# A change to a kernel

A Trainium2 kernel in raw Bass. Each change is traced through the code before it is run; then its result is given, and at the end why.

## The inputs

From the reference program:

~~~python
kernel_name = 'mk_prb_d1_jaxref_r8_b80a78'
~~~

The reference program's inputs, by name, type and shape:

~~~text
L0_attn_x: float32 [2, 2048, 128]
L0_attn_W_spin: float32 [128, 128]
L0_attn_b_spin: float32 [128]
L0_attn_W_global: float32 [128, 128]
L0_attn_W_J: float32 [128, 128]
L0_attn_beta: float32 [1]
L0_ffn_Wg: float32 [16, 128]
L0_ffn_bg: float32 [16]
L0_ffn_Wgu: float32 [16, 128, 256]
L0_ffn_bgu: float32 [16, 256]
L0_ffn_Wd: float32 [16, 128, 128]
L0_ffn_bd: float32 [16, 128]
~~~

## The kernel

This version passes the check below. Parts that the changes do not touch are left out, as marked.

~~~python
from contextlib import ExitStack
import concourse.bass as bass
from concourse import mybir
F32 = mybir.dt.float32
F32R = mybir.dt.float32r
BF16 = mybir.dt.bfloat16
U32 = mybir.dt.uint32
I32 = mybir.dt.int32
ALU = mybir.AluOpType
ACT = mybir.ActivationFunctionType
AX = mybir.AxisListType
P = 128
EPS = 1e-5
LIMIT = 7.0
ALPHA = 1.702
def build(nc, x, W_spin, b_spin, W_global, W_J, beta, Wg, bg, Wgu, bgu, Wd, bd, out):
    NB, N, D = x.shape
    NE, _, F2 = Wgu.shape
    F = F2 // 2
    assert D == P and F == P and N == 2048 and NB == 2 and NE == 16
    TB = N // P
    NT = NB * TB
    CB = TB // 4
    NCH = NT // 4
    NSB = NCH
    STEPS = NSB * TB
    NSLOT_TILES = 2 * NT + NE
    NG = NSLOT_TILES // 4
    WC = F2 + D
    AC = D + NE
    SCALE = 1.0 / float(D) ** 0.5
    BIG = 3.0e38
    LAG = 2
    RING = 4
    MOE_AT = 5 * TB - 4
    x_v = x.rearrange("b (p t) d -> b p t d", p=P)
    out_v = out.rearrange("b (p t) d -> b p t d", p=P)
    slots_x = nc.dram_tensor("slots_x", [NSLOT_TILES * P, D], F32, kind="Internal").ap()
    slots_y = nc.dram_tensor("slots_y", [NSLOT_TILES * P, 2 * D], F32, kind="Internal").ap()
    b_d = nc.dram_tensor("b_d", [NE, 2 * D], F32, kind="Internal").ap()
    b_slots = nc.dram_tensor("b_slots", [2, NSLOT_TILES * D], F32, kind="Internal").ap()
    eid_d = nc.dram_tensor("eid_d", [NSLOT_TILES, 1], I32, kind="Internal").ap()
    slots_x_v = slots_x.rearrange("(s p) d -> p s d", p=P)
    slots_y_v = slots_y.rearrange("(s p) d -> p s d", p=P)
    with ExitStack() as ctx:
        def sb(name, shape, dt=F32):
            return ctx.enter_context(nc.sbuf_tensor(name, shape, dt))
        def over(*groups):
            for group in groups[:-1]:
                with ExitStack() as turn:
                    yield [turn.enter_context(nc.sbuf_tensor(*t)) for t in group]
            yield [sb(*t) for t in groups[-1]]
        def sem(name):
            return ctx.enter_context(nc.semaphore(name))
# ... lines 55 to 68 left out
        (_, w_f), (w2,) = over((("w_pad", [P, NE, WC], F32), ("w_f", [P, NE, WC], F32)), (("w2", [P, 2, NE, WC], F32R),))
# ... lines 70 to 76 left out
        th = sb("th", [P, 512])
        ident = sb("ident", [P, P])
        onesr = sb("onesr", [P, P], F32R)
        tri = sb("tri", [P, P], BF16)
# ... lines 81 to 85 left out
        AE = sb("AE", [P, NB, D + 2])
# ... lines 87 to 116 left out
        MASK = bufs[6].rearrange("p (e t) -> p e t", e=NE)
# ... lines 118 to 120 left out
        def slot_hl(k):
            return tuple(w[:, k].rearrange("p (a b) -> p a b", a=4) for w in (ph, pl))
        slotT = [slot_hl(0), slot_hl(1)]
        gatedT = [slot_hl(2), slot_hl(3)]
        PS = ctx.enter_context(nc.psum_tensor("PS", [P, 8, 512], F32))
        S = PS[:, 0:3]
        E = PS[:, 3]
        MX = PS[:, 4:6]
        O = PS[:, 6:8]
        T = MX
# ... lines 131 to 137 left out
        xn_ready = [sem(f"xn_ready{c}") for c in range(NCH)]
        folded, turned_w, w_out = sem("folded"), sem("turned_w"), sem("w_out")
        w_cut, bend_fill, bend_out = sem("w_cut"), sem("bend_fill"), sem("bend_out")
        h_fill, h_out, h_cut = sem("h_fill"), sem("h_out"), sem("h_cut")
# ... lines 142 to 168 left out
        TURN_AT = {1 + 2 * i: 4 + i for i in range(4)}
        SPIN_AT = {4 + h: [(1, h)] for h in range(8)}
        GLOBAL_AT = {12: 0, 14: 1}
        COUNT_AT = {16: 0, 17: 1}
        ROW_HI_AT = {32 + c: c for c in range(CB)}
        ROW_LO_AT = {44 + c: c for c in range(CB)}
        WEIGHT_HI_AT = {20 + 2 * n: n for n in range(NE)}
        WEIGHT_LO_AT = {**{28 + n: (n,) for n in range(4)}, **{40 + n: (n,) for n in range(4, 8)},
                        **{60 + n: (8 + 2 * n, 9 + 2 * n) for n in range(4)}}
        def field_at(i):
            k, r = divmod(i - 24, TB)
            return (k, r // 2) if k >= 0 and r in (0, 2) and k != 7 else None
        def query_at(i):
            if i in (4 * TB - 1, 4 * TB + 12):
                return 6 if i == 4 * TB - 1 else None
            return i // TB + 2 if i % TB == 12 and i // TB + 2 < NSB else None
# ... lines 185 to 203 left out
        def e_at(use):
            return O[:, 1] if use[0] == "S" and use[2] % 2 else E
        def e_before(use):
            n = e_no[use]
            odd = [use[0] == "S" and use[2] % 2 for use in e_order[:n + 1]]
            return max([m + 1 for m in range(n) if odd[m] == odd[n]], default=0)
        def mx_no(k, q):
            return k * 17 + q
        def maxima_at(j):
            return range(-(-4 * j // 3), -(-4 * (j + 1) // 3)) if j < 12 else ()
        def rows_fill(g):
            return g if isinstance(g, int) and g < 3 else 2 * g - 3
        def gated_fill(g):
            return g + NG if isinstance(g, int) and g >= NG - 3 else 2 * g + 4
        def bc(ap, shape, at):
            return ap.unsqueeze(at).broadcast_to(shape)
        def tiles4(ap):
            return ap.rearrange("p (a b) -> p a b", a=4)
# ... lines 222 to 225 left out
                def load_x(c):
                    b, t = c // CB, 4 * (c % CB)
                    sp.dma_start(xn[:, 4 * c:4 * c + 4], x_v[b][:, t:t + 4]).then_inc(ld_x[c], 16)
# ... lines 229 to 256 left out
                def tokens_in(k):
                    if k >= 2:
                        sp.wait_ge(x_added, k - 1)
                    sp.dma_start(xs[:, k % 2], x_v[k // CB][:, 4 * (k % CB):4 * (k % CB) + 4]).then_inc(ld_x[k], 16)
# ... lines 261 to 272 left out
                def bias_in(g, u):
                    if not (isinstance(g, int) and g < 2):
                        sp.wait_ge(y_done, 2 * g - 2)
                    sp.dma_start(wb[0:2, u].bitcast(F32), b_slots[:, bass.ds(512 * g, 512)]).then_inc(b_in[u], 16)
# ... lines 277 to 287 left out
                def rows_in(g, u):
                    sp.wait_ge(t_fill, rows_fill(g) + 1)
                    sp.dma_start(xy[:, u], slots_x_v[:, bass.ds(4 * g + 8, 4)]).then_inc(xg_in[u], 16)
                def results_out(g, u):
                    if isinstance(g, int) and g == NG:
                        sp.wait_ge(y_last, 2)
                    elif isinstance(g, int) and g == NG + 1:
                        sp.wait_ge(y_last, 3)
                        sp.wait_ge(y_ready, 2 * NG - 3)
                    else:
                        sp.wait_ge(y_ready, 2 * g - 2)
                    sp.dma_start(slots_y_v[:, bass.ds(4 * g - 8, 4)], yr[:, u]).then_inc(y_out[u], 16)
# ... lines 300 to 325 left out
        def _(pool):
            g = nc.gpsimd
            g.memset(ident[:], 0.0).then_inc(consts, 1)
            g.memset(epsc[:], EPS).then_inc(consts, 1)
            g.memset(bend[:, 0:1], 0.0).then_inc(consts, 1)
            pool.wait_ge(consts, 3)
            g.affine_select(out=ident[:], in_=ident[:], compare_op=ALU.not_equal, fill=1.0, base=0,
                            pattern=[[-1, P]], channel_multiplier=1).then_inc(consts, 1)
            g.memset(tri[:], 1.0).then_inc(consts, 1)
            pool.wait_ge(consts, 5)
            g.affine_select(out=tri[:], in_=tri[:], compare_op=ALU.is_gt, fill=0.0, base=0,
                            pattern=[[1, P]], channel_multiplier=-1).then_inc(consts, 1)
            g.memset(onesb[:], 1.0).then_inc(consts, 1)
            g.memset(onesr[:].bitcast(F32), 1.0).then_inc(consts, 1)
            g.iota(iot[:], [[1, NSLOT_TILES]], base=0, channel_multiplier=0).then_inc(consts, 1)
            g.memset(xs[:, 0], 0.0).then_inc(consts, 1)
            g.memset(nmz[:], 0.0).then_inc(consts, 1)
            g.memset(AE[:, :, D:D + 2], 0.0).then_inc(consts, 1)
            pool.wait_ge(consts, 12)
            g.memset(AE[0:1, :, D:D + 1], 1.0).then_inc(consts, 1)
            g.memset(nhalf[:], -0.5).then_inc(consts, 1)
            g.memset(wb[:].bitcast(F32), 0.0).then_inc(wb_clear, 1)
            g.iota(pidx[:], [[0, 1]], base=0, channel_multiplier=1).then_inc(route_consts, 1)
            def rows_hi(c):
                g.tensor_copy(rows[c // CB][:, 0, 4 * (c % CB):4 * (c % CB) + 4], xn[:, 4 * c:4 * c + 4]).then_inc(row_h[c // CB], 1)
            def rows_lo(c):
                b, t = c // CB, 4 * (c % CB)
                g.tensor_tensor(rows[b][:, 1, t:t + 4], xn[:, 4 * c:4 * c + 4], rows[b][:, 0, t:t + 4].bitcast(F32),
                                ALU.subtract).then_inc(row_l[b], 1)
            def rows_of(c):
                rows_hi(c)
                pool.wait_ge(row_h[0], c + 1)
                rows_lo(c)
            def scales(c):
                n, q = c - CB, slice(4 * c, 4 * c + 4)
                pool.wait_ge(dev_in, c + 1)
                g.tensor_scalar(mv[:, q, 1], mv[:, q, 1], EPS, None, ALU.add).then_inc(var_up, 1)
                g.tensor_scalar(mv[:, q, 0], mv[:, q, 0], -1.0, None, ALU.mult).then_inc(var_up, 1)
                pool.wait_ge(var_up, 2 * n + 2)
                g.tensor_tensor(rstd[:, q], mv[:, q, 1], nhalf[:], ALU.pow).then_inc(root, 1)
                pool.wait_ge(root, n + 1)
                g.tensor_tensor(shift[:, q], mv[:, q, 0], rstd[:, q], ALU.mult).then_inc(scale_ready, 1)
            for c in range(CB):
                pool.wait_ge(xn_ready[c], 1)
            pool.wait_ge(consts, 14)
            rows_of(0)
            rows_of(1)
            scales(4)
            rows_of(2)
            rows_of(3)
            def fold(k):
                q = slice(k * NE // 4, (k + 1) * NE // 4)
                g.tensor_tensor(w_f[:, q, 0:F2], w_f[:, q, 0:F2], wgu0[:, q], ALU.subtract).then_inc(wfold, 1)
            scales(5)
            pool.wait_ge(ld_e, 32)
            pool.wait_ge(ld_e0, 16)
            fold(0)
            fold(1)
            for c in range(6, NCH):
                scales(c)
                if c >= 6:
                    pool.wait_ge(scale_ready, c - CB + 1)
                    for t in range(4 * c, 4 * c + 4):
                        ins = g.tensor_scalar(xn[:, t, 1:D], xn[:, t, 1:D], rstd[:, t:t + 1], shift[:, t:t + 1], ALU.mult, ALU.add)
                    ins.then_inc(xn_ready[c], 1)
            pool.wait_ge(xn_ready[NCH - 1], 1)
            fold(2)
            fold(3)
            pool.wait_ge(wfold, 4)
            g.memset(MASK, 1.0).then_inc(route_consts, 1)
            g.tensor_scalar(rev, iot[:, 0:NE], -1.0, float(NE), ALU.mult, ALU.add).then_inc(route_consts, 1)
            g.tensor_scalar(j128, iot[:, 0:NT], float(P), None, ALU.mult).then_inc(route_consts, 1)
            pool.wait_ge(route_consts, 2)
            g.memset(MASK[:, :, 0:1], 0.0).then_inc(route_consts, 1)
            flat, half = [P, NE, NT], [P, TB, NE]
            oh3 = ohb.rearrange("p (t e) -> p t e", t=NT)
            for b in range(NB):
                tb = slice(b * TB, b * TB + TB)
                for c in range(2):
                    pool.wait_ge(route_dve, 3 * b + c + 1)
                    g.tensor_tensor(KEY[:, tb], KEY[:, tb], bc(rev, half, 1), ALU.mult).then_inc(route_pool, 1)
                if b:
                    pool.wait_ge(exp_dlt, 1)
                    g.tensor_scalar(mk[:, 7], mk[:, 5], 1.0, None, ALU.add).then_inc(share, 1)
                pool.wait_ge(route_dve, 3 * b + 3)
                g.tensor_tensor(oh3[:, tb], OH1[:, tb], OH2[:, tb], ALU.add).then_inc(oh_ready, 1)
            pool.wait_ge(share, 2)
            g.tensor_tensor(w12[:, 1], w12[:, 0], mk[:, 5], ALU.mult).then_inc(share, 1)
            INC_E, TOT_E = (w.rearrange("p (e t) -> p e t", e=NE) for w in (bufs[4], bufs[3]))
            pool.wait_ge(route_dve, 7)
            g.tensor_tensor(INC_E, INC_E, TOT_E, ALU.subtract).then_inc(route_pool, 1)
            pool.wait_ge(route_dve, 8)
            pool.wait_ge(route_pool, 5)
            g.tensor_tensor(INC_E, INC_E, bc(small[:, 4], flat, 2), ALU.add).then_inc(route_pool, 1)
            pool.wait_ge(route_dve, 9)
            g.tensor_tensor(KEY, OH1, RANK, ALU.mult).then_inc(route_pool, 1)
            g.tensor_tensor(TOT, OH2, RANK, ALU.mult).then_inc(route_pool, 1)
            pool.wait_ge(zeroed, 16)
            pool.wait_ge(s_hi, s_no["T", NCH - 1] + 1)
            for c in range(2):
                if c:
                    pool.wait_ge(eid_ready, 1)
                    pool.wait_ge(bd_kept, 16)
                    pool.indirect_dma_start(b_rows[:].rearrange("t s n -> t (s n)").bitcast(F32), None, b_d,
                                            bass.IndirectOffsetOnAxis(ap=eid_u[0:NSLOT_TILES], axis=0)).then_inc(b_found, 16)
                    pool.wait_ge(route_done, 1)
                    g.memset(rows[1][:, 0, :, 0:1].bitcast(F32), 1.0)
                    g.memset(rows[1][:, 1, :, 0:1].bitcast(F32), 0.0).then_inc(row_c, 1)
                pool.wait_ge(routed, c + 1)
                pool.wait_ge(share, 3)
                for q in range(4):
                    if c:
                        pool.wait_ge(scat[0][q], 16 * NT // 4)
                    part = slice(q * NT // 4, (q + 1) * NT // 4)
                    g.tensor_copy(xn[:, part, 0], w12[:, c, part]).then_inc(weights_in, 1)
                    pool.wait_ge(weights_in, 4 * c + q + 1)
                    for t in range(part.start, part.stop):
                        pool.indirect_dma_start(slots_x, bass.IndirectOffsetOnAxis(ap=posu[:, c, t:t + 1], axis=0),
                                                xn[:, t], None).then_inc(scat[c][0 if c else q], 16)
            def weights_out(n):
                u = n % 2
                pool.wait_ge(xg_in[u], 16 * (n // 2 + 1))
                g.tensor_copy(w_slot[:, n], xy[:, u, :, 0]).then_inc(w_kept, 1)
                pool.wait_ge(w_kept, n + 1)
                g.memset(xy[:, u, :, 0], 1.0).then_inc(ones_in, 1)
            weights_out(0)
            weights_out(1)
            for n in range(NG):
                u = n % 2
                if n + 2 < NG:
                    weights_out(n + 2)
                pool.wait_ge(up_ready, n + 1)
                pool.wait_ge(gate_ready, n + 1)
                g.tensor_tensor(gu_sb[:, u, 1], gu_sb[:, u, 1], gu_sb[:, u, 0], ALU.mult).then_inc(au_ready, 1)
            pool.wait_ge(y_out[0], 16 * (NG // 2))
            pool.wait_ge(y_out[1], 16 * (NG // 2))
            for k in range(NSB):
                for c in range(2):
                    if c and k >= 2:
                        pool.wait_ge(both_added, k - 1)
                    if c == 0 and k >= 4:
                        pool.wait_ge(stored[k - 4], 16)
                    for t in range(4):
                        pool.indirect_dma_start((made[:, k % 4], gy[:, k % 2])[c][:, t], None, slots_y,
                                                bass.IndirectOffsetOnAxis(ap=posu[:, c, 4 * k + t:4 * k + t + 1], axis=0)
                                                ).then_inc(gat[k] if k < 7 else (gat_last, gat_half[t // 2])[c], 16)
        @block.tensor
        def _(pe):
            mm, turn = nc.tensor.matmul, nc.tensor.transpose
            def three(o, ah, al, bh, bl, start=True, stop=True):
                mm(o, ah, bh, start=start, stop=False)
                mm(o, ah, bl, start=False, stop=False)
                return mm(o, al, bh, start=False, stop=stop)
            def s_bank(*use):
                n = s_no[use]
                if n >= 3:
                    pe.wait_ge(s_lo, n - 2)
                return S[:, n % 3]
            def e_bank(*use):
                if e_before(use):
                    pe.wait_ge(e_free, e_before(use))
                return e_at(use)
            def mx_bank(k, q):
                n = mx_no(k, q)
                if n >= 2:
                    before, use = divmod(n - 2, 17)
                    if use == 16:
                        pe.wait_ge(cr_done, before + 1)
                    else:
                        pe.wait_ge(mx_free, 16 * before + use + 1)
                return MX[:, n % 2]
            pe.wait_ge(consts, 4)
            pe.wait_ge(folded, 2)
            pe.wait_ge(ld_g, 48)
            pe.wait_ge(ld_w, 48)
            turn(O[:, 0, 0:P], spinT[:], ident[:])
            turn(O[:, 0, P:P + NE], wg_f[:], ident[0:NE, 0:NE])
            turn(O[:, 0, 2 * P:3 * P], w3_st[:, 2], ident[:]).then_inc(turned_w, 1)
            mm(O[:, 1, 0:P], w3_st[:, 1], spinT[:], start=True, stop=True).then_inc(bend_fill, 1)
            def turn_tokens(c):
                o = s_bank("T", c)
                pe.wait_ge(xn_ready[c], 1)
                for a in range(4):
                    m = turn(o[:, a * P:(a + 1) * P], xn[:, 4 * c + a], ident[:])
                m.then_inc(s_fill, 1)
            def queries(k):
                o = s_bank("G", k)
                b, c = k // CB, k % CB
                pe.wait_ge(s_lo, s_no["T", k] + 1)
                xh, xl = (xT[b][:, a, 512 * c:512 * c + 512] for a in range(2))
                three(o, Hh[:], Hl[:], xh, xl).then_inc(s_fill, 1)
            def maxima(k, q, a, c):
                o = mx_bank(k, q)
                if q == 0:
                    pe.wait_ge(s_hi, s_no["G", k] + 1)
                mm(o, gq[:, k % 3, 0, a * P:(a + 1) * P], xT[k // CB][:, 0, 512 * c:512 * c + 512],
                   start=True, stop=True).then_inc(mx_fill, 1)
            def shift_row(k):
                o = mx_bank(k, 16)
                pe.wait_ge(nmz_ready, k + 1)
                for a in range(4):
                    m = turn(o[:, a * P:(a + 1) * P], nmz[:, a], ident[:])
                m.then_inc(mx_fill, 1)
            def idle_products(n):
                for _ in range(n):
                    mm(O[:, 1, P:2 * P], ident[:], ident[:], start=True, stop=True)
            turn_tokens(0)
            pe.wait_ge(bend_out, 1)
            pe.wait_ge(w_out, 1)
            mm(O[:, 1, P:2 * P], spinT[:], bend[:], start=True, stop=True)
            mm(O[:, 1, 2 * P:3 * P], spinT[:], wglT[:], start=True, stop=True).then_inc(h_fill, 1)
            turn_tokens(1)
            pe.wait_ge(h_cut, 1)
            idle_products(3)
            turn_tokens(2)
            idle_products(3)
            queries(0)
            turn_tokens(3)
            def spins_and_logits(b, h):
                o = e_bank("S", b, h)
                pe.wait_ge(s_lo, s_no["T", CB * b + h // 2] + 1)
                for a in range(2):
                    t = 2 * h + a
                    tok = slice(t * P, (t + 1) * P)
                    m = three(o[:, a * AC:(a + 1) * AC], xT[b][:, 0, tok], xT[b][:, 1, tok], RGh[:], RGl[:])
                m.then_inc(e_fill, 1)
            pe.wait_ge(w_cut, 1)
            for c in range(CB):
                pe.wait_ge(s_hi, s_no["T", c] + 1)
                if c == 2:
                    queries(1)
                for a in range(4):
                    maxima(0, 4 * c + a, a, c)
                    if a % 2:
                        spins_and_logits(0, 2 * c + a // 2)
            pe.wait_ge(consts, 13)
            shift_row(0)
            def turn_slots(u, bank, count):
                pe.wait_ge(ones_in, count)
                for a in range(4):
                    m = turn(T[:, bank, a * P:(a + 1) * P], xy[:, u, a], ident[:])
                m.then_inc(t_fill, 1)
            def score(i):
                k, j = divmod(i, TB)
                b = k // CB
                o = s_bank("X", i)
                if MOE_AT <= i < MOE_AT + 3:
                    pe.wait_ge(up_ready, NG if s_no["X", i] % 3 == 2 else NG - 1)
                if j == 0:
                    pe.wait_ge(cr_done, k + 1)
                    if b and k == CB:
                        pe.wait_ge(s_lo, s_no["T", NCH - 1] + 1)
                three(o, xT[b][:, 0, j * P:(j + 1) * P], xT[b][:, 1, j * P:(j + 1) * P],
                      gq[:, k % 3, 0], gq[:, k % 3, 1]).then_inc(s_fill, 1)
            def values(i):
                k, j = divmod(i, TB)
                b = k // CB
                if j == 0 and k >= 2:
                    pe.wait_ge(o_kept, k - 1)
                if i == MOE_AT:
                    pe.wait_ge(y_last, 3)
                if i == 5 * TB:
                    pe.wait_ge(y_ready, 2 * NG - 3)
                if k == 0 and j % 4 == 0:
                    pe.wait_ge(row_l[0], j // 4 + 1)
                if k == CB and j == 0:
                    pe.wait_ge(row_l[1], CB)
                    pe.wait_ge(row_c, 1)
                pe.wait_ge(s_lo, s_no["X", i] + 1)
                m = three(O[:, k % 2], rows[b][:, 0, j], rows[b][:, 1, j], ph[:, i % RING], pl[:, i % RING],
                          start=j == 0 or i == MOE_AT, stop=j == TB - 1 or i == MOE_AT - 1)
                m.then_inc(pv_done, 1)
            def global_row(b):
                o = e_bank("M", b)
                pe.wait_ge(mean_ready, b + 1)
                mm(o[:, 0:P], mean_bc[:], Cg[:], start=True, stop=True).then_inc(e_fill, 1)
            def count_pairs(k):
                o = e_bank("R", k)
                pe.wait_ge(oh_ready, 2)
                mm(o, (onesb, tri)[k][:], ohb, start=True, stop=True).then_inc(e_fill, 1)
            def fields(k, h):
                if (k, h) == (7, 1):
                    pe.wait_ge(cr_done, NSB)
                o = MX[:, 0] if (k, h) == (7, 1) else e_bank("F", k, h)
                b = k // CB
                pe.wait_ge(o_kept, k + 1 + (k == 7 and h))
                pe.wait_ge(e_free, e_no["M", b] + 1)
                for a in range(2):
                    w, q = D + 2, slice((2 * h + a) * P, (2 * h + a + 1) * P)
                    if k == MOE_AT // TB:
                        mm(o[:, a * w:(a + 1) * w], oT_part[:, q], AE[:, b], start=True, stop=False)
                    m = mm(o[:, a * w:(a + 1) * w], oT[:, q], AE[:, b], start=k != MOE_AT // TB, stop=True)
                m.then_inc(e_fill, 1)
            def step(i):
                k, j = divmod(i, TB)
                if not MOE_AT <= i < MOE_AT + 4:
                    score(i)
                if i in TURN_AT:
                    turn_tokens(TURN_AT[i])
                if query_at(i):
                    queries(query_at(i))
                if k + 1 < NSB:
                    for q in maxima_at(j):
                        maxima(k + 1, q, q // 4, q % 4)
                    if j == 13:
                        shift_row(k + 1)
                if i >= LAG and not MOE_AT <= i < MOE_AT + LAG:
                    values(i - LAG)
                if i in (MOE_AT - 2, MOE_AT - 1):
                    pe.wait_ge(mx_free, 16 * (MOE_AT // TB + 1) + 15 + i % 2)
                    turn_slots(i % 2, 1 - i % 2, i % 2 + 1)
                for use in SPIN_AT.get(i, ()):
                    spins_and_logits(*use)
                if i in GLOBAL_AT:
                    global_row(GLOBAL_AT[i])
                if i in COUNT_AT:
                    count_pairs(COUNT_AT[i])
                if field_at(i):
                    fields(*field_at(i))
            for i in range(MOE_AT):
                step(i)
            w_all = w2[:].rearrange("p s e n -> p s (e n)")
            wh2, wl2 = w_all[:, 0], w_all[:, 1]
            def experts_of(g):
                _, columns = nc.values_load_multi_w_load_instructions(
                    cols_of[:, g], engines=(mybir.EngineType.PE,), min_val=0, max_val=(NE - 1) * WC,
                    skip_runtime_bounds_check_because="the chip's own list of experts")
                return columns
            def gate_up(u, columns):
                xh, xl = slotT[u]
                for a, e in enumerate(columns):
                    cols = bass.ds(e, F2)
                    m = three(PS[:, 2 * u + a // 2, (a % 2) * F2:(a % 2 + 1) * F2], xh[:, a], xl[:, a], wh2[:, cols], wl2[:, cols])
                m.then_inc(gu_done, 1)
            def turn_gated(g, u, bank):
                pe.wait_ge(ga_ready, g + 1)
                for a in range(4):
                    m = turn(T[:, bank, a * P:(a + 1) * P], gu_sb[:, u, 1, a * P:(a + 1) * P], ident[:])
                m.then_inc(t_fill, 1)
            def down(g, u, columns):
                gh, gl = gatedT[u]
                for h in range(2):
                    o = O[:, h].rearrange("p (a s n) -> p a s n", a=2, s=2)
                    if isinstance(g, int) and g == NG - 1:
                        pe.wait_ge(y_last, h + 1)
                    elif not (isinstance(g, int) and g == 0):
                        pe.wait_ge(y_ready, 2 * g + h - 1)
                    cols = [bass.ds(columns[2 * h + a] + F2, D) for a in range(2)]
                    for a in range(2):
                        mm(o[:, a], gh[:, 2 * h + a], w_all[:, :, cols[a]], start=a == 0, stop=False)
                    for a in range(2):
                        mm(o[:, a, 0], gl[:, 2 * h + a], wh2[:, cols[a]], start=False, stop=False)
                    if h == 0:
                        pe.wait_ge(b_in[u], b_uses(g, u))
                    m = mm(o[:, :, 0], onesr[:], wb[:, u, 2 * P * h:2 * P * h + 2 * P], start=False, stop=True)
                    m.then_inc(y_done, 1)
            def b_uses(g, u):
                return 8 * (g - u) + 16
            def expert_step(g, columns, rows=True, results=True):
                u = g % 2
                pe.wait_ge(t_lo, rows_fill(g) + 1)
                gate_up(u, columns[g])
                if rows:
                    pe.wait_ge(t_lo, rows_fill(g + 1) + 1)
                    turn_slots(u, 0, g + 3)
                if g + 1 < NG:
                    columns[g + 1] = experts_of(g + 1)
                if results:
                    pe.wait_ge(t_lo, gated_fill(g - 2) + 1)
                turn_gated(g - 1, 1 - u, 1)
                if results:
                    down(g - 2, u, columns.pop(g - 2))
            values(MOE_AT - 2)
            values(MOE_AT - 1)
            pe.wait_ge(cols_in, 16)
            columns = {0: experts_of(0)}
            pe.wait_ge(w_lo, NE)
            pe.wait_ge(t_lo, rows_fill(0) + 1)
            pe.wait_ge(s_lo, s_no["X", MOE_AT - 1] + 1)
            gate_up(0, columns[0])
            pe.wait_ge(t_lo, rows_fill(1) + 1)
            turn_slots(0, 0, 3)
            pe.wait_ge(e_free, e_no["F", 3, 1] + 1)
            columns[1] = experts_of(1)
            expert_step(1, columns, results=False)
            for g in range(2, NG):
                expert_step(g, columns, rows=g + 2 < NG)
            score(MOE_AT)
            pe.wait_ge(t_lo, gated_fill(NG - 2) + 1)
            down(NG - 2, 0, columns[NG - 2])
            turn_gated(NG - 1, 1, 0)
            score(MOE_AT + 1)
            score(MOE_AT + 2)
            pe.wait_ge(t_lo, gated_fill(NG - 1) + 1)
            down(NG - 1, 1, columns[NG - 1])
            score(MOE_AT + 3)
            for i in range(MOE_AT, STEPS):
                step(i)
            for i in range(STEPS - LAG, STEPS):
                values(i)
            fields(7, 0)
            fields(7, 1)
        @block.scalar
        def _(act):
            A = nc.scalar.activation
            def deviation(c):
                act.wait_ge(dev_in, c + 1)
                A(rstd[:, 4 * c:4 * c + 4], mv[:, 4 * c:4 * c + 4, 1], ACT.Sqrt, bias=epsc[:]).then_inc(dev_out, 1)
            def normalise(c, first=0, last=4):
                if c < CB:
                    act.wait_ge(rstd_ready, c + 1)
                else:
                    act.wait_ge(scale_ready, c - CB + 1)
                for t in range(4 * c + first, 4 * c + last):
                    ins = A(xn[:, t, 1:D], xn[:, t, 1:D], ACT.Identity, bias=shift[:, t:t + 1], scale=rstd[:, t:t + 1])
                if last == 4:
                    ins.then_inc(xn_ready[c], 1)
            def tokens_hi(c):
                n, b = s_no["T", c], c // CB
                act.wait_ge(s_fill, n + 1)
                A(xT[b][:, 0, 512 * (c % CB):512 * (c % CB) + 512], S[:, n % 3], ACT.Identity,
                  accum_out=xsum[:, b, c % CB:c % CB + 1]).then_inc(s_hi, 1)
            def queries_hi(k):
                n = s_no["G", k]
                act.wait_ge(s_fill, n + 1)
                A(gq[:, k % 3, 0], S[:, n % 3], ACT.Copy).then_inc(s_hi, 1)
            def spins_out(b, h):
                act.wait_ge(e_fill, e_no["S", b, h] + 1)
                t = b * TB + 2 * h
                A(sl[:, t:t + 2], e_at(("S", b, h))[:, 0:2 * AC].rearrange("p (a n) -> p a n", a=2), ACT.Copy).then_inc(e_free, 1)
            act.wait_ge(consts, 3)
            A(warm[:], epsc[:], ACT.Sqrt)
            deviation(0)
            act.wait_ge(turned_w, 1)
            A(wglT[:], O[:, 0, 2 * P:3 * P], ACT.Copy).then_inc(w_out, 1)
            act.wait_ge(bend_fill, 1)
            A(bend[:, 1:P], O[:, 1, 1:P], ACT.Copy, scale=SCALE).then_inc(bend_out, 1)
# ... lines 763 to 770 left out
            tokens_hi(1)
            A(RGh[:], O[:, 0, 0:AC], ACT.Copy).then_inc(w_out, 1)
            tokens_hi(2)
            queries_hi(0)
# ... lines 775 to 777 left out
            A(AE[:, 0, 0:D], O[:, 0, 0:D], ACT.Copy)
            A(AE[:, 1, 0:D], O[:, 0, 0:D], ACT.Copy).then_inc(w_out, 1)
            A(warm[:], epsc[:], ACT.Exp)
            spins_out(0, 0)
# ... lines 782 to 793 left out
            def exponent(i):
                n = s_no["X", i]
                act.wait_ge(s_fill, n + 1)
                A(S[:, n % 3], S[:, n % 3], ACT.Exp).then_inc(exp_done, 1)
            def prob_hi(i):
                n = s_no["X", i]
                if i >= RING:
                    act.wait_ge(pv_done, i - RING + 1)
                if MOE_AT <= i < MOE_AT + 2:
                    act.wait_ge(gu_done, NG - 1 + i - MOE_AT)
                if MOE_AT + 2 <= i < MOE_AT + 4:
                    act.wait_ge(y_done, 2 * (NG - 3 + i - MOE_AT))
                act.wait_ge(exp_done, i + 1)
                A(ph[:, i % RING], S[:, n % 3], ACT.Copy).then_inc(s_hi, 1)
            def shift_in(k):
                n = mx_no(k, 16)
                act.wait_ge(mx_fill, n + 1)
                A(gq[0:1, k % 3, 0], MX[0:1, n % 2], ACT.Copy).then_inc(cr_done, 1)
            def values_hi(k):
                act.wait_ge(pv_done, TB * (k + 1))
                A(oT[:], O[:, k % 2], ACT.Copy).then_inc(o_kept, 1)
            def rows_hi(n, bank, g, u):
                if not (isinstance(g, int) and g < 2):
                    act.wait_ge(gu_done, g - 1)
                act.wait_ge(t_fill, n + 1)
                A(slotT[u][0], tiles4(T[:, bank]), ACT.Copy).then_inc(t_hi, 1)
            def mean_out(b):
                act.wait_ge(mean_in, b + 1)
                if b:
                    act.wait_ge(e_fill, e_no["M", b - 1] + 1)
                A(mean_bc[:], ident[:], ACT.Identity, bias=xsum[:, b, CB:CB + 1], scale=0.0).then_inc(mean_ready, 1)
            def squash(k):
                act.wait_ge(e_free, e_no["F", k, 1] + 1)
                if k == 0:
                    act.wait_ge(ld_o, 16)
                A(field[:, 4 * k:4 * k + 4], field[:, 4 * k:4 * k + 4], ACT.Tanh, scale=betac[:]).then_inc(tanh_ready, 1)
# ... lines 830 to 874 left out
            def gated_hi(n, bank, g, u):
                if not (isinstance(g, int) and g < 2):
                    act.wait_ge(y_done, 2 * g - 2)
                act.wait_ge(t_fill, n + 1)
                A(gatedT[u][0], tiles4(T[:, bank]), ACT.Copy).then_inc(t_hi, 1)
            def sigmoid_half(g, u):
                act.wait_ge(gate_ready, g + 1)
                if not (isinstance(g, int) and g == 0):
                    act.wait_ge(ga_ready, g)
                A(th[:], gu_sb[:, u, 0], ACT.Tanh, scale=ALPHA).then_inc(th_ready, 1)
            def y_copy(g, u):
                if g >= 2:
                    act.wait_ge(y_out[u], 16 * (g // 2))
                for h in range(2):
                    act.wait_ge(y_done, 2 * g + h + 1)
                    for a in range(2):
                        ins = A(yr[:, u, 2 * h + a], O[:, h, 2 * D * a:2 * D * a + 2 * D], ACT.Copy,
                                scale=w_slot[:, g, 2 * h + a:2 * h + a + 1])
                    ins.then_inc(y_ready, 1)
# ... lines 894 to 925 left out
        def _(dve):
            v = nc.vector
            count = [0]
            def link(ins):
                count[0] += 1
                ins.then_inc(dchain, 1)
                dve.wait_ge(dchain, count[0])
            def moments(c):
                dve.wait_ge(ld_x[c], 16)
                for t in range(4 * c, 4 * c + 4):
                    ins = v.bn_stats(stats[:, t], xn[:, t])
                link(ins)
                for t in range(4 * c, 4 * c + 4):
                    ins = v.bn_aggr(mv[:, t], stats[:, t])
                ins.then_inc(dev_in, 1)
                v.memset(xn[:, 4 * c:4 * c + 4, 0:1], 1.0)
            def inverse(c):
                dve.wait_ge(dev_out, c + 1)
                r = rstd[:, 4 * c:4 * c + 4]
                link(v.reciprocal(r, r))
                v.scalar_tensor_tensor(out=shift[:, 4 * c:4 * c + 4], in0=mv[:, 4 * c:4 * c + 4, 0], scalar=-1.0, in1=r,
                                       op0=ALU.mult, op1=ALU.mult).then_inc(rstd_ready, 1)
            def normalise(c):
                if c < CB:
                    dve.wait_ge(rstd_ready, c + 1)
                    for t in range(4 * c, 4 * c + 4):
                        ins = v.tensor_scalar(xn[:, t, 1:D], xn[:, t, 1:D], rstd[:, t:t + 1], shift[:, t:t + 1], ALU.mult, ALU.add)
                else:
                    dve.wait_ge(scale_ready, c - CB + 1)
                    for t in range(4 * c, 4 * c + 4):
                        ins = v.scalar_tensor_tensor(out=xn[:, t, 1:D], in0=xn[:, t, 1:D], scalar=rstd[:, t:t + 1],
                                                     in1=shift[:, t:t + 1].broadcast_to([P, D - 1]), op0=ALU.mult, op1=ALU.add)
                ins.then_inc(xn_ready[c], 1)
            def lo(use, dst, high):
                n = s_no[use]
                dve.wait_ge(s_hi, n + 1)
                v.tensor_tensor(dst, S[:, n % 3], high.bitcast(F32), ALU.subtract).then_inc(s_lo, 1)
            def tokens_lo(c):
                xh, xl = (xT[c // CB][:, a, 512 * (c % CB):512 * (c % CB) + 512] for a in range(2))
                lo(("T", c), xl, xh)
            def queries_lo(k):
                lo(("G", k), gq[:, k % 3, 1], gq[:, k % 3, 0])
            def prob_lo(i):
                lo(("X", i), pl[:, i % RING], ph[:, i % RING])
            def maximum(k, q, a, c):
                n = mx_no(k, q)
                dve.wait_ge(mx_fill, n + 1)
                v.tensor_reduce(mx4[:, a, c:c + 1], MX[:, n % 2], AX.X, ALU.max).then_inc(mx_free, 1)
            def shifts(k):
                dve.wait_ge(mx_free, 16 * k + 16)
                v.tensor_reduce(nmz[:, :, 0], mx4[:], AX.X, ALU.max, negate=True).then_inc(nmz_ready, 1)
            def mean_step(b):
                dve.wait_ge(s_hi, s_no["T", CB * b + CB - 1] + 1)
                v.tensor_reduce(xsum[:, b, CB:CB + 1], xsum[:, b, 0:CB], AX.X, ALU.add).then_inc(mean_in, 1)
            def global_in(b):
                dve.wait_ge(e_fill, e_no["M", b] + 1)
                dve.wait_ge(w_cut, 1)
                v.tensor_tensor(AE[0:1, b, 0:D], E[0:1, 0:P], brow[:], ALU.add).then_inc(e_free, 1)
            def combine(k, h):
                w = D + 2
                dve.wait_ge(e_fill, e_no["F", k, h] + 1)
                parts = (MX[:, 0] if (k, h) == (7, 1) else E)[:, 0:2 * w].rearrange("p (a n) -> p a n", a=2)
                link(v.reciprocal(rden[:, 2 * h:2 * h + 2], parts[:, :, D]))
                for a in range(2):
                    t = 4 * k + 2 * h + a
                    ins = v.scalar_tensor_tensor(out=field[:, t], in0=parts[:, a, 0:D], scalar=rden[:, 2 * h + a:2 * h + a + 1],
                                                 in1=field[:, t], op0=ALU.mult, op1=ALU.add)
                ins.then_inc(e_free, 1)
# ... lines 994 to 1011 left out
            tokens_lo(1)
            dve.wait_ge(w_out, 2)
            v.tensor_tensor(RGl[:], O[:, 0, 0:AC], RGh[:].bitcast(F32), ALU.subtract).then_inc(w_cut, 1)
            tokens_lo(2)
# ... lines 1016 to 1035 left out
            TOT_F, INC_F = bufs[3], bufs[4]
            TOT_E, INC_E, KEY_E = (w.rearrange(by_expert, e=NE) for w in (bufs[3], bufs[4], bufs[0]))
# ... lines 1038 to 1101 left out
            CHOOSE_AT = {7: (0, 0), 9: (0, 1), 10: (0, 2), 11: (0, 3), 12: (1, 0), 13: (1, 1), 14: (1, 2), 15: (1, 3)}
            ROUTE_AT = {16: 4, 17: 5, 18: 6, 19: 7, 20: 8, 22: 9, 23: 10, 24: 11, 25: 12}
            def slot_lo(n, bank, pair):
                dve.wait_ge(t_hi, n + 1)
                v.tensor_tensor(pair[1], tiles4(T[:, bank]), pair[0].bitcast(F32), ALU.subtract).then_inc(t_lo, 1)
            def add_x(k):
                dve.wait_ge(ld_x[k], 32)
                dve.wait_ge(tanh_ready, k + 1)
                f = field[:, 4 * k:4 * k + 4]
                v.tensor_tensor(f, f, xs[:, k % 2], ALU.add).then_inc(x_added, 1)
            def add_both(k):
                dve.wait_ge(gat[k], 128)
                v.tensor_tensor(made[:, k % 4], made[:, k % 4], gy[:, k % 2], ALU.add).then_inc(both_added, 1)
            def add_parts(k):
                dve.wait_ge(both_added, k + 1)
                m = made[:, k % 4]
                v.tensor_tensor(m[:, :, 0:D], m[:, :, 0:D], m[:, :, D:2 * D], ALU.add).then_inc(parts_added, 1)
            def finish(k):
                dve.wait_ge(parts_added, k + 1)
                dve.wait_ge(x_added, k + 1)
                m = made[:, k % 4, :, 0:D]
                v.tensor_tensor(m, m, field[:, 4 * k:4 * k + 4], ALU.add).then_inc(fin_ready, 1)
            ADD_X_AT = {40: 0, 54: 1, 66: 2, 78: 3, 94: 4, 110: 5, 126: 6}
            BOTH_AT = {MOE_AT + 11 + 6 * k: k for k in range(7)}
            PARTS_AT = {MOE_AT + 12 + 6 * k: k for k in range(7)}
            FINISH_AT = {MOE_AT + 13 + 6 * k + 2 * (k == 6): k for k in range(7)}
# ... lines 1128 to 1176 left out
            def gate_up(g, u):
                dve.wait_ge(gu_done, g + 1)
                t3 = PS[:, 2 * u:2 * u + 2].rearrange("p b (a f s) -> p (b a) f s", a=2, s=2)
                gate, up = (gu_sb[:, u, s].rearrange("p (a f) -> p a f", a=4) for s in range(2))
                v.tensor_scalar(gate, t3[:, :, :, 0], LIMIT, 0.5, ALU.min, ALU.mult).then_inc(gate_ready, 1)
                v.tensor_scalar(up, t3[:, :, :, 1], 1.0 - LIMIT, 1.0 + LIMIT, ALU.max, ALU.min).then_inc(up_ready, 1)
            def gated(g, u):
                dve.wait_ge(th_ready, g + 1)
                dve.wait_ge(au_ready, g + 1)
                v.scalar_tensor_tensor(out=gu_sb[:, u, 1], in0=th[:], scalar=1.0, in1=gu_sb[:, u, 1],
                                       op0=ALU.add, op1=ALU.mult).then_inc(ga_ready, 1)
            def expert_step(g, u, rows=True):
                gate_up(g, u)
                if rows:
                    slot_lo(rows_fill(g + 2), 0, slotT[u])
                slot_lo(gated_fill(g - 1), 1, gatedT[1 - u])
                gated(g, u)
# ... lines 1194 to 1202 left out
            def y_copy(g, u, halves=2):
                dve.wait_ge(y_out[u], 16 * (g // 2))
                for h in range(halves):
                    dve.wait_ge(y_done, 2 * g + h + 1)
                    for a in range(2):
                        ins = v.tensor_scalar(yr[:, u, 2 * h + a], O[:, h, 2 * D * a:2 * D * a + 2 * D],
                                              w_slot[:, g, 2 * h + a:2 * h + a + 1], None, ALU.mult)
                    ins.then_inc(y_last, 1)
# ... lines 1211 to 1232 left out
_INS = ["L0_attn_x", "L0_attn_W_spin", "L0_attn_b_spin", "L0_attn_W_global", "L0_attn_W_J", "L0_attn_beta",
        "L0_ffn_Wg", "L0_ffn_bg", "L0_ffn_Wgu", "L0_ffn_bgu", "L0_ffn_Wd", "L0_ffn_bd"]
def kernel(**inputs):
# ... lines 1236 to 1241 left out
    for name in _INS:
        a = _np.ascontiguousarray(inputs[name])
        arrays[f"in_{name}"] = a
        args.append(nc.dram_tensor(f"in_{name}", a.shape, _mybir.dt.from_np(a.dtype), kind="ExternalInput").ap())
    shape = inputs["L0_attn_x"].shape
    args.append(nc.dram_tensor("out_y", shape, _mybir.dt.float32, kind="ExternalOutput").ap())
# ... lines 1248 to 1251 left out
~~~

## The check

Each version is built for the chip and then run in the instruction-level simulator with its race detector on. The run must end, and the outputs must be finite and agree with the reference within bounds. A version can fail by a data race, a semaphore race, a deadlock, NaN or inf, wrong values, a read of memory that it has not written, or a refusal by the build. The simulator fills memory that was never written with NaN and refuses most reads of bytes that still belong to an earlier tile.

## Change 1, to the kernel above

~~~diff
--- before.py
+++ after.py
@@ -529,6 +529,9 @@
             def idle_products(n):
                 for _ in range(n):
                     mm(O[:, 1, P:2 * P], ident[:], ident[:], start=True, stop=True)
+            def busy_products(n):
+                for _ in range(n):
+                    mm(O[:, 0, 3 * P:4 * P], ident[:], ident[:], start=True, stop=True)
             turn_tokens(0)
             pe.wait_ge(bend_out, 1)
             pe.wait_ge(w_out, 1)
@@ -558,6 +561,8 @@
                     maxima(0, 4 * c + a, a, c)
                     if a % 2:
                         spins_and_logits(0, 2 * c + a // 2)
+                if c < 2:
+                    busy_products((18, 8)[c])
             pe.wait_ge(consts, 13)
             shift_row(0)
             def turn_slots(u, bank, count):
~~~

### Trace

1. The diff, hunk by hunk.
- Hunk 1 adds `busy_products(n)`: n matmuls `mm(O[:, 0, 3 * P:4 * P], ident[:], ident[:], start=True, stop=True)`. `O = PS[:, 6:8]`, so the output is bank 6, columns 384 to 511, 128 partitions. No semaphore is added.
- Hunk 2 calls it on TensorE inside `for c in range(CB)` (CB = 4), with 18 products after c = 0 and 8 after c = 1.

2. Legality. `ident` is an fp32 [128, 128] SBUF tile and the output is 128 fp32 columns inside one bank. The write from GpSimd is the fourth `consts` increment, and TensorE has passed `pe.wait_ge(consts, 4)`; that fourth increment follows `pool.wait_ge(consts, 3)`. The operands are legal and written.

3. Are columns 384:512 of bank 6 read by anyone? The early writes `turn(O[:, 0, 0:P] ...)`, `O[:, 0, P:P + NE]` and `O[:, 0, 2 * P:3 * P]` cover 0:144 and 256:384. The readers take `2 * P:3 * P`, `0:AC` (AC = 144) and `0:D`. No byte is shared. `start=True` clears written-bits and leaves data alone, and no accumulation group is open in bank 6 here. The next printed TensorE user is `values(0)`, whose first matmul has `start=j == 0` and overwrites all 512 columns. Values are unchanged.

4. Disjoint columns are not sufficient. The Trainium skill, "PSUM — Partial Sum Buffer", states that two engines on one bank and quadrant collide even at disjoint columns, so every early reader of bank 6 must finish before the first new product.

5. The `wglT` copy: `A(wglT[:], O[:, 0, 2 * P:3 * P], ACT.Copy).then_inc(w_out, 1)` is the first printed `w_out` increment. TensorE passes `pe.wait_ge(w_out, 1)` long before the loop. Closed.

6. The `RGh` and `RGl` reads: `A(RGh[:], O[:, 0, 0:AC] ...).then_inc(w_out, 1)` makes 2 among printed increments. VectorE does `dve.wait_ge(w_out, 2)` and then `RGl ... .then_inc(w_cut, 1)`. TensorE has `pe.wait_ge(w_cut, 1)` just before the loop, which orders both reads ahead of it.

7. The `AE` copies: `A(AE[:, 0, 0:D], O[:, 0, 0:D], ACT.Copy)` and `A(AE[:, 1, 0:D], O[:, 0, 0:D], ACT.Copy).then_inc(w_out, 1)` read bank 6 on all quadrants. On ScalarE they stand after `tokens_hi(2)` and `queries_hi(0)`, and before `spins_out(0, 0)`. Their increment brings `w_out` to 3. No printed TensorE line waits for 3, so an order must come from a wait on a later ScalarE instruction or through another engine.

8. Trip c = 0, every TensorE wait before the 18 products:
- `pe.wait_ge(s_hi, s_no["T", 0] + 1)`: `tokens_hi(0)`, the first S use.
- `maxima(0, 0, 0, 0)`: `s_hi` of `("G", 0)`, which is `queries_hi(0)`, ahead of the `AE` copies.
- `mx_bank(0, q)`: none for q = 0, 1; `mx_free >= 1` and `>= 2` for q = 2, 3, both from VectorE's `maximum`.
- `spins_and_logits(0, 0)`: first use of E (bank 3), `e_before` 0; `s_lo` of `("T", 0)`.
- `spins_and_logits(0, 1)`: h is odd, so `O[:, 1]` (bank 7). In `e_before`, no m < 1 has the same parity, so 0 and no wait.

This takes `("S", 0, 0)` and `("S", 0, 1)` as the first two entries of `e_order`, as TensorE issues them. No wait here names a ScalarE instruction at or after the `AE` copies.

9. Could VectorE carry the order through `mx_free >= 2`? `maximum` waits only on `mx_fill`. The printed VectorE wait on `w_out` is for 2, not 3. Lines 775 to 777 and 1016 to 1035 are left out, so any further VectorE wait and its position cannot be read. In the printed lines `w_cut` comes from `RGl` and depends on `w_out` 2.

10. So the 18 writes into bank 6 have no printed order against the two `AE` reads, in either direction. Those reads follow `queries_hi(0)`, which is also what releases `maxima(0, 0, ...)`. The two short copies may well finish earlier in time, but no semaphore states it.

11. Trip c = 1: `spins_and_logits(0, 2)` has `e_before` 1 and waits `e_free >= 1`. That comes from `spins_out(0, 0)`, after the `AE` copies on ScalarE's strict FIFO queue. The 8 products are far better covered. Trips c = 2 and 3 add none.

12. Counts and deadlock: the products neither wait nor increment, and matmuls complete in program order, so `s_fill`, `mx_fill` and `e_fill` keep their meaning. No cycle appears.

13. Weighing. Values, legality and semaphore counts hold. The one fault found is the TensorE write to bank 6 after c = 0 against ScalarE's `AE` reads of the same bank and quadrants, at disjoint columns. A pass would need an unprinted link from `w_out` 3 or from a later ScalarE instruction, or a check that goes by bytes alone. The forecast is a PSUM bank conflict.

Verdict before the run: it fails with a data race (chance of passing: 40 in 100).

### Result

The version failed with a data race.

~~~text
PsumBankConflict: PSUM bank conflict (core 0): PE WRITE(PS) and the earlier Activation READ(PS) both use PSUM bank 6, partitions 0-31, and nothing orders them: the earlier instruction is Activation instruction #22 and engine PE is only synchronized with Activation instructions through #18.
Prior Instruction I-4917 : ACT Activation out=[dt.float32@AE_set+130:[[260, 128], [1, 128]]] in=[dt.float32@PS_set+3072:[[4096, 128], [1, 128]], 0, 1, 0] func=ActivationFunctionType.Copy  update:S[w_out]++1
Current Instruction I-1007 :  PE Matmult out=[dt.float32@PS_set+3456:[[4096, 128], [1, 128]]] in=[dt.float32@ident_set:[[128, 128], [1, 128]], dt.float32@ident_set:[[128, 128], [1, 128]]] start_tensor_calc=True stop_tensor_calc=True tile_size=(128, 128) tile_position=(0, 0) 
  Fil
~~~

## Trying a fix

Steps 7 to 10 found this fault. Activation #22, output `AE_set+130` with `w_out` update, is the second `AE` copy; PE's write at `PS_set+3456` is bank 6, column 384. PE's knowledge of Activation ends at #18. A repair can make the products wait for #22; the first `e_free` increment, from `spins_out(0, 0)`, follows it.

~~~diff
--- before.py
+++ after.py
@@ -563,4 +563,5 @@
                         spins_and_logits(0, 2 * c + a // 2)
                 if c < 2:
+                    pe.wait_ge(e_free, 1)
                     busy_products((18, 8)[c])
             pe.wait_ge(consts, 13)
~~~

`e_free` at 1 means `spins_out(0, 0)` is complete, and it follows both `AE` copies on ScalarE. Its `e_fill` comes from `spins_and_logits(0, 0)`, already issued, so no cycle shows. `spins_and_logits(0, 2)` already waits for the same count, so later increments should raise no new semaphore race. At c = 1 the wait is redundant. The remaining risk is a left-out reader of bank 6 or a left-out ScalarE wait; both seem unlikely. Chance of passing: 88 in 100.

The patched version passed the check.

The run confirms that the `e_free` wait orders the new products behind both `AE` copies; the patched version was not run on a chip. It cures the fault and keeps all 26 products. At c = 0 TensorE also waits for `A(warm[:], epsc[:], ACT.Exp)` and `spins_out(0, 0)`, which is more than the order behind the copies needs. That the first `e_free` increment is `spins_out(0, 0)` rests partly on left-out lines.

## Why change 1 failed

The rule is in the message and in the Trainium skill, "PSUM — Partial Sum Buffer": two engines on one bank and quadrant need an order even at disjoint columns.

Before the change, the next printed TensorE write to bank 6 after the `AE` copies was `values(0)`. It comes after the `e_free` waits, which are likely met by `spins_out`, issued behind the copies.

By that page, an overlap in time on a chip raises `PSUM_COLLISION` and mostly gives the reader wrong data, here `AE`; whether the two overlap was not run.

The trace in hindsight. Steps 4, 7, 8 and 10 decided it: a bank-level rule, no printed TensorE wait for `w_out` 3, and no c = 0 wait on a ScalarE instruction at or after the `AE` copies.

Steps 6, 7 and 9 rested on left-out lines, step 8 on an assumed `e_order`. The message settles step 9 and both doubts of step 13: no unprinted link reaches the second copy, and the checker goes by bank, not bytes. Step 11 saw that `e_free` at 1 covers the 8 products. The patched version moves that same cover ahead of the 18, and its pass agrees with step 11.

To carry over. When filler matmuls are aimed at unused columns of a PSUM bank in raw Bass, list every ScalarE and VectorE access to that bank and quadrant. For each engine, find a wait, direct or through another engine, that orders its last earlier access ahead of the first new matmul, and one that orders its next later access behind the last new matmul.
